# A change to a kernel

A Trainium2 kernel in raw Bass. Each change is traced through the code before it is run; then its result is given, and at the end why.

## The inputs

The reference program's inputs, by name, type and shape:

~~~text
L0_attn_x: float32 [2, 1024, 128]
L0_attn_W_qkv: float32 [128, 384]
L0_attn_b_qkv: float32 [384]
L0_attn_W_proj: float32 [128, 128]
L0_attn_b_proj: float32 [128]
L0_ffn_gate_w: float32 [128, 16]
L0_ffn_gate_b: float32 [16]
L0_ffn_shared_wg: float32 [128, 64]
L0_ffn_shared_wu: float32 [128, 64]
L0_ffn_shared_wd: float32 [64, 128]
L0_ffn_experts_wg: float32 [16, 128, 64]
L0_ffn_experts_wu: float32 [16, 128, 64]
L0_ffn_experts_wd: float32 [16, 64, 128]
~~~

## The kernel

This version passes the check below. Parts that the changes do not touch are left out, as marked.

~~~python
from contextlib import ExitStack
import concourse.bass as bass
# ... lines 3 to 8 stand in the diff
AX_X = mybir.AxisListType.X
P = 128
B, T, C = 2, 1024, 128
H = 16
DH = C // H
NT = B * T // P
TB = T // P
E = 16
I = 64
NCH = E // 2
SLAB = 512
NS = B * T // SLAB
TPS = SLAB // P
EPS = 1e-5
GH = 4
NG = B * H // GH
SPLIT = ((0, 0), (0, 1), (1, 0), (0, 2), (2, 0), (1, 1))
ROWS_D = len(SPLIT) * DH
ROWS_B = 2 * 3 * TB
ROWS_1 = ROWS_D + ROWS_B
ROWS_2 = ROWS_1 + 3
# ... lines 30 to 34 left out
def bf16_parts(a):
    parts, rest = [], np.asarray(a, np.float64)
    for _ in range(3):
# ... lines 38 to 41 left out
def constants():
# ... lines 43 to 52 left out
        for p, part in enumerate(bf16_parts(sl[h] * coef)):
            q[p * TB:(p + 1) * TB, h] = part
        for p, part in enumerate(bf16_parts(-sl[h] * coef * away)):
            q[(3 + p) * TB:(4 + p) * TB, h] = part
    k = np.ones((ROWS_B + 3, T), bf)
    k[0:3 * TB] = np.tile(away * here, (3, 1)).astype(bf)
    k[3 * TB:6 * TB] = np.tile(here, (3, 1)).astype(bf)
# ... lines 60 to 74 left out
class Mem:
    pass
def allocate(nc, ctx):
    m = Mem()
# ... lines 79 to 93 stand in the diff
    m.b_qk = sb("b_qk_s", 2)
    m.stats = sb("stats", NT * 6)
    m.mv = sb("mean_var", NT * 2)
    m.rs = sb("rstd", NT * 4)
    m.max_a = sb("max_off_diagonal", GH * TB)
# ... lines 99 to 114 stand in the diff
    var_eps, sd, r, t = rs[:, 0], rs[:, 1], rs[:, 2], rs[:, 3]
    def on_vector(dve, link):
        for n in range(NT):
            last = dve.bn_stats(st[:, n], m.x[:, n])
        link(last)
        for n in range(NT):
            last = dve.bn_aggr(mv[:, n], st[:, n])
        link(last)
        dve.tensor_scalar(var_eps, mv[:, :, 1], EPS, None, ALU.add).then_inc(var_ready, 1)
        dve.wait_ge(sd_ready, 1)
        link(dve.reciprocal(r, sd))
        link(dve.tensor_tensor(t, r, r, ALU.mult))
        link(dve.tensor_tensor(sd, t, var_eps, ALU.mult))
        link(dve.tensor_scalar(t, sd, -0.5, 1.5, ALU.mult, ALU.add))
        link(dve.tensor_tensor(sd, t, r, ALU.mult))
# ... lines 130 to 135 stand in the diff
        for s in range(NS):
            act.wait_ge(xt_psum, s + 1)
            act.activation(xT[:, s * SLAB:(s + 1) * SLAB], m.ps[:, s * 512:(s + 1) * 512],
                           ACT.Copy).then_inc(xt_ready, 1)
    def on_tensor(pe):
        for s in range(NS):
            for j in range(TPS):
                n = s * TPS + j
# ... lines 144 to 150 stand in the diff
    def __call__(self, ins):
# ... lines 152 to 185 stand in the diff
        shared_ps, out_ps = bank[6], bank[7]
# ... lines 187 to 205 stand in the diff
                if x_in is not None:
                    for s in range(2):
# ... lines 208 to 256 stand in the diff
                if x_in is not None:
                    dve.wait_ge(x_in_s, 32)
# ... lines 259 to 264 stand in the diff
                dve.wait_ge(logits_s, 1)
                dve.tensor_tensor(wts, logit_ps, m.gate_b[:, :].unsqueeze(1).to_broadcast([P, NT, E]),
                                  ALU.add).then_inc(z_s, 1)
                dve.wait_ge(tanh_s, 1)
                link(dve.tensor_scalar(sig[:, :, 0:E], wts, 0.5, 0.5, ALU.mult, ALU.add))
                for n in range(NT):
                    ins = dve.max(top[:, n], sig[:, n, 0:E])
                link(ins)
                link(dve.tensor_copy(two[:, :, 0:2], top[:, :, 0:2]))
                for n in range(NT):
                    ins = dve.match_replace(rep[:, n], two[:, n], sig[:, n], 0.0)
# ... lines 276 to 278 left out
                link(dve.reciprocal(inv, sums))
                link(dve.tensor_tensor(wts, wts, inv.unsqueeze(2).to_broadcast([P, NT, E]), ALU.mult))
                link(dve.tensor_copy(parts[:, :, 0], wts))
                link(dve.tensor_tensor(wts, wts, parts[:, :, 0], ALU.subtract))
# ... lines 283 to 326 stand in the diff
                    ins = pe.transpose(wT_ps[:, n * P:(n + 1) * P],
# ... lines 328 to 378 stand in the diff
        v = m.v[:, :].rearrange("p (b g t k) -> p b g t k", b=B, g=H // GH, t=TB)
        bank = [m.ps[:, b * 512:(b + 1) * 512] for b in range(8)]
# ... lines 381 to 394 stand in the diff
            return parts[:, b, w, k, at:at + SLAB]
        with nc.Block() as block:
            @block.sync
            def _(sp):
                sp.dma_start(w_qkv, d["W_qkv"]).then_inc(w_s, 16)
# ... lines 400 to 419 stand in the diff
            def _(act):
                ln_scalar(act)
                for n, (s, w) in enumerate(order):
                    act.wait_ge(full_s, n + 1)
                    act.activation(part(s, w, 0), rest[n % 2], ACT.Copy).then_inc(p1_s, 1)
                    act.wait_ge(r1_s, n + 1)
                    act.activation(part(s, w, 1), rest[n % 2], ACT.Copy).then_inc(p2_s, 1)
            @block.gpsimd
            def _(pool):
                for n, (s, w) in enumerate(order):
                    pool.wait_ge(p2_s, n + 1)
                    pool.tensor_tensor(part(s, w, 2), rest[n % 2], part(s, w, 1), ALU.subtract).then_inc(p3_s, 1)
            @block.vector
            def _(dve):
# ... lines 434 to 449 left out
                for n in range(NT):
# ... lines 451 to 453 left out
                    dve.tensor_tensor(v[:, b, :, t], v_ps[n // TPS][:, n % TPS * P:(n % TPS + 1) * P].rearrange(
                        "p (g k) -> p g k", g=H // GH), b_v.rearrange("p (g k) -> p g k", g=H // GH),
                        ALU.add).then_inc(vdone_s, 1)
            @block.tensor
            def _(pe):
                ln_tensor(pe)
                pe.wait_ge(xt_ready, NS)
                pe.wait_ge(w_s, 64)
                for n, (s, w) in enumerate(order):
                    pe.matmul(qk_ps[n], w_qkv[:, w * C:(w + 1) * C], xT[:, s * SLAB:(s + 1) * SLAB],
                              start=True, stop=True).then_inc(qk_s, 1)
                for n in range(NT):
                    if n % TPS == 0:
                        pe.wait_ge(full_s, n // TPS + 1)
                    ins = pe.matmul(v_ps[n // TPS][:, n % TPS * P:(n % TPS + 1) * P], xT[:, n * P:(n + 1) * P],
# ... lines 469 to 474 stand in the diff
TILES_IN = [3, 3, 3, 3] + [2] * 10 + [0, 0]
TURN = 3
USES = TILES + 2
# ... lines 478 to 490 stand in the diff
        acc_ps = m.ps[:, 3072:4096]
        parts = m.max_parts[:, :].rearrange("p (k n) -> p k n", k=3)
        recip = m.recip[:, :].rearrange("p (t j) -> p t j", t=TB)
        vinit_s = sem("v_init")
        exp_table_s = sem("decay_exp")
        table_s = sem("decay")
        d_ready_s = sem("double_ready")
        d_free_s = sem("double_free")
        link_s = sem("link")
        parts_s = sem("max_parts")
        rows_s = sem("max_rows")
        score_s = sem("scores")
        exp_s = sem("exp")
        decay_s = sem("decayed")
        pv_s = sem("pv")
        y_s = sem("y")
        vg_s = sem("v_group")
# ... lines 508 to 514 left out
            return USES - 2 if early(g) else USES - 1
        def turn_of(g, n):
            return (start_of(g) + n if early(g) else n) % 2
# ... lines 518 to 524 stand in the diff
                def rows(g):
                    sp.wait_ge(d_free_s, start_of(g) + maxima_use(g) + 1)
                    for k in range(3):
                        sp.dma_start(m.q[ROWS_1 + k:ROWS_1 + k + 1, group_cols(g, 0, GH * T)].rearrange(
                            "o (n t) -> o n t", n=TILES), m.max_rows[k * TILES:(k + 1) * TILES, :]
# ... lines 530 to 536 stand in the diff
                    if last:
                        return
# ... lines 539 to 551 stand in the diff
                pool.memset(m.vcur[:, :], 0.0).then_inc(vinit_s, 1)
                pool.wait_ge(vinit_s, 1)
                pool.memset(v_group[:, :, :, DH:DH + 1], 1.0).then_inc(vinit_s, 1)
                pool.wait_ge(vinit_s, 2)
                def body(g, first):
                    n = 0
                    pool.wait_ge(exp_table_s, 16 * (g + 1))
                    for q in range(QUADS):
                        if q == 1:
                            if not first:
                                pool.wait_ge(pv_s, g * QUADS)
                            pool.tensor_copy(v_group[:, :, :, 0:DH], m.v[:, bass.ts(g, TB * GH * DH)].rearrange(
                                "p (t j k) -> p t j k", t=TB, j=GH)).then_inc(vg_s, 1)
# ... lines 565 to 567 left out
                        at = q // 2 % (TB // 2) * P
# ... lines 569 to 577 left out
            def _(act):
# ... lines 579 to 583 left out
                def body(g, first):
                    for q in range(QUADS):
                        if not first or q >= SLOTS:
                            act.wait_ge(pv_s, g * QUADS + q - SLOTS + 1)
                        for j in range(GH):
                            u = q * GH + j
                            act.wait_ge(score_s, g * UNITS + u + 1)
                            act.activation(probs[:, q % SLOTS, j], score_ps[u % 2], ACT.Exp).then_inc(exp_s, 1)
                        if q == LAG - 1 and not first:
                            result(g - 1)
# ... lines 594 to 601 left out
                def tile(g, t):
                    n = tile_use(g, t)
                    u = start_of(g) + n
                    dve.wait_ge(d_ready_s, u + 1)
                    ps = double[turn_of(g, n)]
                    j = t // TB
                    if t == 0 and not (isinstance(g, int) and g == 0):
                        dve.wait_ge(table_s, 16 * g)
                    if not isinstance(u, int) or u > 1:
                        dve.wait_ge(d_free_s, u - 1)
                    dve.tensor_reduce(m.max_a[:, t:t + 1], ps[:, 0:T - P], AX_X, ALU.max)
                    dve.tensor_tensor_reduce(
                        m.junk[:, turn_of(g, n) * P:(turn_of(g, n) + 1) * P], ps[:, T - P:T],
                        decay[:, j * P:(j + 1) * P], 1.0, -3.0e38, ALU.add, ALU.max,
                        m.max_b[:, t:t + 1]).then_inc(d_free_s, 1)
# ... lines 617 to 645 left out
                def body(g, first, last):
                    t = 0
                    for q in range(QUADS):
                        if q == TURN and last:
                            result(g - 1, start_of(NG), turn_of(NG, 0), split_links(NG) - 1)
                        elif q == TURN and not first:
                            result(g - 1, start_of(g + 1) + RESULTS_AT, turn_of(g + 1, RESULTS_AT),
                                   split_links(g + 1) - 1)
                        if last:
                            continue
                        for _ in range(TILES_IN[q]):
                            tile(g + 1, t)
                            t += 1
                    if not last:
                        split(g + 1)
# ... lines 661 to 670 left out
            def _(pe):
# ... lines 672 to 696 left out
                def result(g, u_group, n):
                    double_free(u_group, n)
                    pe.wait_ge(y_s, 2 * (g + 1))
                    for t in range(TB):
                        ins = pe.transpose(double[turn_of(u_group, n)][:, t * P:(t + 1) * P], m.y[:, t * P:(t + 1) * P],
# ... lines 702 to 711 left out
                def pv(g, q):
                    s, n = divmod(q, 2)
                    if has_diagonal(q):
                        pe.wait_ge(decay_s, g * TB + sum(has_diagonal(x) for x in range(q + 1)))
                    else:
                        pe.wait_ge(exp_s, g * UNITS + (q + 1) * GH)
# ... lines 718 to 721 left out
                    for j in range(GH):
                        ins = pe.matmul(acc_ps[32 * j:32 * (j + 1), n * SLAB:(n + 1) * SLAB], v_group[:, s, j],
                                        probs[:, q % SLOTS, j], start=(s == 0), stop=(s == TB - 1),
                                        skip_group_check=True)
                    ins.then_inc(pv_s, 1)
                def body(g, first, last):
                    t = 0
# ... lines 729 to 734 stand in the diff
                            else:
                                result(g - 1, g + 1, RESULTS_AT)
# ... lines 737 to 756 stand in the diff
                body(0, True, False)
                with pe.Fori(1, NG - 1) as g:
                    body(g, False, False)
                body(NG - 1, False, True)
                for q in range(QUADS - LAG, QUADS):
                    pv(NG - 1, q)
                result(NG - 1, NG, 1)
def project_phase(nc, m):
# ... lines 765 to 772 stand in the diff
            @block.scalar
            def _(act):
                for s in range(NS):
                    act.wait_ge(turned_s, s + 1)
                    act.activation(yT[:, s * SLAB:(s + 1) * SLAB], m.ps[:, s * 512:(s + 1) * 512],
                                   ACT.Copy).then_inc(yt_s, 1)
            @block.vector
            def _(dve):
                for b in range(B):
                    dve.tensor_copy(y[:, b].rearrange("p t g k -> p g t k"), v[:, b]).then_inc(y_s, 1)
                dve.wait_ge(m.proj_loaded, 32)
                dve.tensor_tensor(m.x, m.x, m.b_proj[:, :].unsqueeze(1).to_broadcast([P, NT, C]),
                                  ALU.add).then_inc(bias_s, 1)
                dve.wait_ge(bias_s, 1)
                for s in range(NS):
                    dve.wait_ge(out_s, s + 1)
                    xs = m.x[:, s * TPS:(s + 1) * TPS]
                    dve.tensor_tensor(xs, m.ps[:, (4 + s) * 512:(5 + s) * 512].rearrange("p (n c) -> p n c", n=TPS),
                                      xs, ALU.add).then_inc(x_s, 1)
                dve.wait_ge(x_s, NS)
            @block.tensor
            def _(pe):
                for n in range(NT):
# ... lines 796 to 798 left out
                    ins = pe.transpose(m.ps[:, n * P:(n + 1) * P], y[:, b, t].rearrange("p g k -> p (g k)"),
                                       m.ident[:, :])
                    if n % TPS == TPS - 1:
                        ins.then_inc(turned_s, 1)
                pe.wait_ge(m.proj_loaded, 32)
                for n in range(NT):
                    if n % TPS == 0:
                        pe.wait_ge(yt_s, n // TPS + 1)
                    ins = pe.matmul(m.ps[:, 2048 + n * P:2048 + (n + 1) * P], yT[:, n * P:(n + 1) * P],
                                    m.w_proj[:, :], start=True, stop=True)
                    if n % TPS == TPS - 1:
                        ins.then_inc(out_s, 1)
def build(nc, d, x_in, out, scratch):
    with ExitStack() as ctx:
# ... lines 813 to 819 stand in the diff
        "L0_ffn_gate_b", "L0_ffn_shared_wg", "L0_ffn_shared_wu", "L0_ffn_shared_wd", "L0_ffn_experts_wg",
        "L0_ffn_experts_wu", "L0_ffn_experts_wd"]
def kernel(**inputs):
# ... lines 823 to 827 left out
    for name, a in {**given, **constants()}.items():
        key = f"in_{name}_dram"
# ... lines 830 to 834 left out
    scratch = nc.dram_tensor("parts_dram", (B, 2, 3, C, T), BF16, kind="Internal").ap()
# ... lines 836 to 838 left out
~~~

## The check

Each version is built for the chip and then run in the instruction-level simulator with its race detector on. The run must end, and the outputs must be finite and agree with the reference within bounds. A version can fail by a data race, a semaphore race, a deadlock, NaN or inf, wrong values, a read of memory that it has not written, or a refusal by the build. The simulator fills memory that was never written with NaN and refuses most reads of bytes that still belong to an earlier tile.

## Change 1, to the kernel above

~~~diff
--- before.py
+++ after.py
@@ -3,6 +3,7 @@
 import numpy as np
 from concourse import mybir
 F32 = mybir.dt.float32
+F32R = mybir.dt.float32r
 BF16 = mybir.dt.bfloat16
 ALU = mybir.AluOpType
 ACT = mybir.ActivationFunctionType
@@ -79,15 +80,17 @@
     def sb(name, cols, dt=F32, rows=P):
         return ctx.enter_context(nc.sbuf_tensor(name, [rows, cols], dt))
     m.x = sb("x", NT * C)[:, :].rearrange("p (n c) -> p n c", n=NT)
-    m.q = sb("q_rows", NG * GH * T, BF16)
-    m.k = sb("k_rows", NG * GH * T, BF16)
-    m.pool = sb("pool", 12288)
+    m.q = sb("q_rows", H * T, BF16)
+    m.k = sb("k_rows", H * T, BF16)
+    m.w_gu = [sb(f"w_gate_up_{k}", (2 * NCH + 1) * P, F32R) for k in ("high", "low")]
+    m.w_dn = [sb(f"w_down_{k}", (NCH + 1) * C, F32R) for k in ("high", "low")]
+    m.w_gate = [sb(f"w_route_{k}", E, F32R) for k in ("high", "low")]
+    m.select = sb("select_s", NCH * P, BF16)
     m.v = sb("v_all", NG * TB * GH * DH)
     m.y = sb("y_group", T)
     m.vcur = sb("v_group", TB * GH * VW)
     m.ident = sb("identity_s", P)
     m.ident_bf = sb("identity_bf_s", P, BF16)
-    m.gate_w = sb("gate_w_s", E)
     m.gate_b = sb("gate_b_s", E)
     m.w_proj = sb("w_proj_s", C)
     m.b_proj = sb("b_proj_s", C)
@@ -99,16 +102,18 @@
     m.max_b = sb("max_diagonal", GH * TB)
     m.max_parts = sb("max_parts", 3 * GH * TB, BF16)
     m.max_rows = sb("max_rows", P, BF16)
+    m.decay = sb("decay_s", GH * P)
     m.junk = sb("junk", 2 * P)
     m.recip = sb("recip", TB * GH)
     m.bias_loaded = ctx.enter_context(nc.semaphore("bias_loaded"))
-    m.rows_loaded = [ctx.enter_context(nc.semaphore(f"rows_loaded{b}")) for b in range(B)]
+    m.rows_0 = ctx.enter_context(nc.semaphore("rows_of_group_0"))
+    m.rows = ctx.enter_context(nc.semaphore("rows_of_later_groups"))
     m.decay_loaded = ctx.enter_context(nc.semaphore("decay_loaded"))
     m.proj_loaded = ctx.enter_context(nc.semaphore("proj_loaded"))
     m.ps = ctx.enter_context(nc.psum_tensor("psum", [P, 8 * 512], F32))
     return m
-def layer_norm(m, x_n, xT, sems):
-    link_sem, var_ready, sd_ready, xn_ready, xt_psum, xt_ready = sems
+def layer_norm(m, x_n, xT, xT_low, sems):
+    link_sem, var_ready, sd_ready, xn_ready, xt_psum, xt_ready, low_ready = sems
     st = m.stats[:, :].rearrange("p (n c) -> p n c", n=NT)
     mv = m.mv[:, :].rearrange("p (n c) -> p n c", n=NT)
     rs = m.rs[:, :].rearrange("p (k n) -> p k n", k=4)
@@ -130,6 +135,12 @@
         for n in range(NT):
             dve.tensor_scalar(x_n[:, n], m.x[:, n], mv[:, n, 0:1], sd[:, n:n + 1],
                               ALU.subtract, ALU.mult).then_inc(xn_ready, 1)
+    def low_on_vector(dve):
+        for s in range(NS):
+            cols = slice(s * SLAB, (s + 1) * SLAB)
+            dve.wait_ge(xt_ready, s + 1)
+            dve.tensor_tensor(xT_low[:, cols], m.ps[:, s * 512:(s + 1) * 512], xT[:, cols].bitcast(F32),
+                              ALU.subtract).then_inc(low_ready, 1)
     def on_scalar(act):
         act.wait_ge(var_ready, 1)
         act.activation(sd, var_eps, ACT.Sqrt).then_inc(sd_ready, 1)
@@ -144,7 +155,7 @@
                 pe.wait_ge(xn_ready, n + 1)
                 last = pe.transpose(m.ps[:, n * P:(n + 1) * P], x_n[:, n], m.ident[:, :])
             last.then_inc(xt_psum, 1)
-    return on_vector, on_scalar, on_tensor
+    return on_vector, low_on_vector, on_scalar, on_tensor
 class Chain:
     def __init__(self, eng, sem):
         self.eng, self.sem, self.done = eng, sem, 0
@@ -152,34 +163,32 @@
         self.done += 1
         ins.then_inc(self.sem, 1)
         self.eng.wait_ge(self.sem, self.done)
+PARTS2 = ((0, 0), (0, 1), (1, 0))
+DOWN_LAG = 2
 def ffn_phase(nc, m, name, d, x_in, x_out):
     with ExitStack() as ctx:
         def sem(what):
             return ctx.enter_context(nc.semaphore(f"{name}_{what}"))
-        pool = m.pool[:, :]
-        cut = [0]
-        def take(cols):
-            cut[0] += cols
-            return pool[:, cut[0] - cols:cut[0]]
-        w_gate = take(E * I).rearrange("p (c k) -> p c k", c=NCH)
-        w_up = take(E * I).rearrange("p (c k) -> p c k", c=NCH)
-        w_sh = take(2 * I)
-        w_down = take((NCH + 1) * C).rearrange("p (c k) -> p c k", c=NCH + 1)
-        select = take(NCH * P // 2).bitcast(BF16)
-        x_n = take(NT * C).rearrange("p (n c) -> p n c", n=NT)
-        xT = take(NT * P)
-        wT = take(NT * P // 2).bitcast(BF16)
-        sig = take(NT * 24).rearrange("p (n e) -> p n e", n=NT)
-        rep = take(NT * 24).rearrange("p (n e) -> p n e", n=NT)
-        top = take(NT * 8).rearrange("p (n e) -> p n e", n=NT)
-        two = take(NT * 8).rearrange("p (n e) -> p n e", n=NT)
-        sums = take(NT)
-        inv = take(NT)
-        wts = take(NT * E).rearrange("p (n e) -> p n e", n=NT)
-        parts = take(NT * 3 * E // 2).bitcast(BF16).rearrange("p (n k e) -> p n k e", n=NT, k=3)
+        def sb(what, cols, dt=F32):
+            return ctx.enter_context(nc.sbuf_tensor(f"{name}_{what}_s", [P, cols], dt))[:, :]
+        x_n = sb("x_n", NT * C).rearrange("p (n c) -> p n c", n=NT)
+        xT = [sb(f"xT_{k}", NT * P, F32R) for k in ("high", "low")]
+        wT = sb("wT", NT * P, BF16)
+        sig = sb("sigmoid", NT * 24).rearrange("p (n e) -> p n e", n=NT)
+        rep = sb("replaced", NT * 24).rearrange("p (n e) -> p n e", n=NT)
+        top = sb("top", NT * 8).rearrange("p (n e) -> p n e", n=NT)
+        two = sb("two", NT * 8).rearrange("p (n e) -> p n e", n=NT)
+        sums = sb("sums", NT)
+        inv = sb("inv", NT)
+        wts = sb("wts", NT * E).rearrange("p (n e) -> p n e", n=NT)
+        parts = sb("parts", NT * 3 * E, BF16).rearrange("p (n k e) -> p n k e", n=NT, k=3)
+        hid = [sb(f"hid{k}", SLAB) for k in range(3)]
+        hid_parts = [[sb(f"hid_{k}{c}", SLAB, F32R) for c in range(NCH + 1)] for k in ("high", "low")]
         th = [m.v[:, s * SLAB:(s + 1) * SLAB] for s in range(3)]
-        hid = [m.y[:, 0:SLAB], m.y[:, SLAB:2 * SLAB], m.v[:, 3 * SLAB:4 * SLAB]]
         silu, gated = m.vcur[:, 0:SLAB], m.vcur[:, SLAB:2 * SLAB]
+        raw_sh, raw_sd, raw_route = m.y[:, 0:2 * I], m.y[:, P:P + C], m.y[:, 2 * P:2 * P + E]
+        raws = [(m.v[:, :], m.w_gu, 0, 2 * NCH * P), (raw_sh, m.w_gu, 2 * NCH * P, P),
+                (m.vcur[:, :], m.w_dn, 0, NCH * C)]
         ps = m.ps
         bank = [ps[:, b * 512:(b + 1) * 512] for b in range(8)]
         gate_ps, up_ps, wt_ps = bank[0:2], bank[2:4], bank[4:6]
@@ -187,19 +196,21 @@
         logit_ps = bank[7][:, 0:NT * E].rearrange("p (n e) -> p n e", n=NT)
         wT_ps = ps[0:3 * E, 4 * 512:6 * 512].bitcast(BF16)
         x_in_s, const_s, route_s, weights_s = sem("x_in"), sem("const"), sem("route"), sem("weights")
+        high_s, low_s = sem("weights_high"), sem("weights_low")
         link_s = sem("link")
-        ln = [link_s, sem("var"), sem("sd"), sem("xn"), sem("xt_psum"), sem("xt")]
-        xt_ready = ln[5]
+        ln = [link_s, sem("var"), sem("sd"), sem("xn"), sem("xt_psum"), sem("xt"), sem("xt_low")]
+        xt_ready, xt_low = ln[5], ln[6]
         logits_s, z_s, tanh_s = sem("logits"), sem("z"), sem("tanh")
         parts_s, wt_psum_s, wt_s = sem("parts"), sem("wt_psum"), sem("wt")
         gu_s = sem("gate_up")
         th_s = sem("tanh_gate")
         hid_s = sem("hidden")
+        hidh_s, hidl_s = sem("hidden_high"), sem("hidden_low")
         down_s = sem("down")
         x_s = sem("x_new")
         store_s = sem("store")
-        ln_vector, ln_scalar, ln_tensor = layer_norm(m, x_n, xT, ln)
-        last = NS - 1
+        ln_vector, ln_low, ln_scalar, ln_tensor = layer_norm(m, x_n, xT[0], xT[1], ln)
+        N = NCH + 1
         with nc.Block() as block:
             @block.sync
             def _(sp):
@@ -208,49 +219,95 @@
                         sp.dma_start(m.x[:, s * NT // 2:(s + 1) * NT // 2],
                                      x_in[:, s * NT // 2:(s + 1) * NT // 2]).then_inc(x_in_s, 16)
                     sp.dma_start(m.ident[:, :], d["identity"]).then_inc(const_s, 16)
+                    sp.dma_start(raw_route, d["gate_w"]).then_inc(route_s, 16)
+                    sp.dma_start(m.gate_b[:, :], d["gate_b"].partition_broadcast(P)).then_inc(route_s, 16)
                     sp.dma_start(m.ident_bf[:, :], d["identity_bf"]).then_inc(const_s, 16)
-                    sp.dma_start(m.gate_w[:, :], d["gate_w"]).then_inc(route_s, 16)
-                    sp.dma_start(m.gate_b[:, :], d["gate_b"].partition_broadcast(P)).then_inc(route_s, 16)
-                sp.dma_start(select[0:3 * E], d["select"]).then_inc(weights_s, 16)
-                sp.dma_start(w_gate.rearrange("p c (e i) -> p (c e) i", e=2),
-                             d["experts_wg"].rearrange("e d i -> d e i")).then_inc(weights_s, 16)
-                sp.dma_start(w_up.rearrange("p c (e i) -> p (c e) i", e=2),
-                             d["experts_wu"].rearrange("e d i -> d e i")).then_inc(weights_s, 16)
-                sp.dma_start(w_sh[:, 0:I], d["shared_wg"]).then_inc(weights_s, 16)
-                sp.dma_start(w_sh[:, I:2 * I], d["shared_wu"]).then_inc(weights_s, 16)
-                sp.dma_start(w_down[:, 0:NCH], d["experts_wd"].rearrange("(c e) i d -> (e i) c d", e=2)
-                             ).then_inc(weights_s, 16)
-                sp.dma_start(w_down[0:I, NCH], d["shared_wd"]).then_inc(weights_s, 16)
-                if x_in is not None:
-                    for b in range(B):
-                        sp.dma_start(m.q[ROWS_D:ROWS_1, b * H * T:(b + 1) * H * T], d["q_bias"]
-                                     ).then_inc(m.bias_loaded, 16)
-                        sp.dma_start(m.k[ROWS_D:ROWS_2, b * H * T:(b + 1) * H * T].rearrange(
-                            "p (h t) -> p h t", h=H), d["k_bias"].unsqueeze(1).to_broadcast([ROWS_B + 3, H, T])
-                                     ).then_inc(m.bias_loaded, 16)
+                    gate_up = m.v[:, :].rearrange("p (w e i) -> p w e i", w=2, e=E)
+                    for w, key in enumerate(("experts_wg", "experts_wu")):
+                        sp.dma_start(gate_up[:, w], d[key].rearrange("e d i -> d e i")).then_inc(weights_s, 16)
+                    sp.dma_start(raw_sh[:, 0:I], d["shared_wg"]).then_inc(weights_s, 16)
+                    sp.dma_start(raw_sh[:, I:2 * I], d["shared_wu"]).then_inc(weights_s, 16)
+                    sp.dma_start(m.vcur[:, :].rearrange("p (c k) -> p c k", c=NCH),
+                                 d["experts_wd"].rearrange("(c e) i d -> (e i) c d", e=2)).then_inc(weights_s, 16)
+                    sp.dma_start(raw_sd[0:I], d["shared_wd"]).then_inc(weights_s, 16)
+                    sp.dma_start(m.select[0:3 * E, :], d["select"]).then_inc(weights_s, 16)
+                    sp.dma_start(m.q[ROWS_D:ROWS_1, :], d["q_bias"]).then_inc(m.bias_loaded, 16)
+                    sp.dma_start(m.k[ROWS_D:ROWS_2, :].rearrange("p (h t) -> p h t", h=H),
+                                 d["k_bias"].unsqueeze(1).to_broadcast([ROWS_B + 3, H, T])
+                                 ).then_inc(m.bias_loaded, 16)
                 if x_out is not None:
                     for s in range(NS):
                         sp.wait_ge(x_s, s + 1)
                         sp.dma_start(x_out[:, s * TPS:(s + 1) * TPS],
                                      m.x[:, s * TPS:(s + 1) * TPS]).then_inc(store_s, 16)
                     sp.wait_ge(store_s, 16 * NS)
+            @block.gpsimd
+            def _(pool):
+                if x_in is not None:
+                    pool.wait_ge(high_s, 1)
+                    pool.tensor_tensor(m.w_gate[1][:, :], raw_route, m.w_gate[0][:, :].bitcast(F32),
+                                       ALU.subtract).then_inc(low_s, 1)
+                    for n, (raw, part, at, size) in enumerate(raws):
+                        pool.wait_ge(high_s, n + 2)
+                        pool.tensor_tensor(part[1][:, at:at + size], raw, part[0][:, at:at + size].bitcast(F32),
+                                           ALU.subtract).then_inc(low_s, 1)
+                    pool.wait_ge(high_s, len(raws) + 2)
+                    pool.tensor_tensor(m.w_dn[1][0:I, NCH * C:N * C], raw_sd[0:I],
+                                       m.w_dn[0][0:I, NCH * C:N * C].bitcast(F32),
+                                       ALU.subtract).then_inc(low_s, 1)
+                def slab(s, first):
+                    for c in range(N):
+                        n = s * N + c
+                        rows = slice(0, P) if c < NCH else slice(0, I)
+                        if not first:
+                            pool.wait_ge(down_s, n - N + 1)
+                        pool.wait_ge(hidh_s, n + 1)
+                        pool.tensor_tensor(hid_parts[1][c][rows], hid[c % 3][rows],
+                                           hid_parts[0][c][rows].bitcast(F32), ALU.subtract).then_inc(hidl_s, 1)
+                slab(0, True)
+                with pool.Fori(1, NS) as s:
+                    slab(s, False)
             @block.scalar
             def _(act):
+                if x_in is not None:
+                    act.wait_ge(route_s, 32)
+                    act.activation(m.w_gate[0][:, :], raw_route, ACT.Copy).then_inc(high_s, 1)
                 ln_scalar(act)
+                if x_in is not None:
+                    act.wait_ge(weights_s, 16 * 7)
+                    for raw, part, at, size in raws:
+                        act.activation(part[0][:, at:at + size], raw, ACT.Copy).then_inc(high_s, 1)
+                    act.activation(m.w_dn[0][0:I, NCH * C:N * C], raw_sd[0:I], ACT.Copy).then_inc(high_s, 1)
                 act.wait_ge(z_s, 1)
                 act.activation(wts, wts, ACT.Tanh, scale=0.5).then_inc(tanh_s, 1)
                 for s in range(2):
                     act.wait_ge(wt_psum_s, s + 1)
                     act.activation(wT[0:3 * E, s * 1024:(s + 1) * 1024],
                                    wT_ps[:, s * 1024:(s + 1) * 1024], ACT.Copy).then_inc(wt_s, 1)
-                def slab(s):
-                    for c in range(NCH + 1):
-                        act.wait_ge(gu_s, s * (NCH + 1) + c + 1)
-                        rows = slice(0, P) if c < NCH else slice(0, I)
-                        gate = gate_ps[c % 2] if c < NCH else shared_ps[rows]
-                        act.activation(th[c % 3][rows], gate, ACT.Tanh, scale=0.5).then_inc(th_s, 1)
-                with act.Fori(0, NS) as s:
-                    slab(s)
+                def tanh(s, c):
+                    act.wait_ge(gu_s, s * N + c + 1)
+                    rows = slice(0, P) if c < NCH else slice(0, I)
+                    gate = gate_ps[c % 2] if c < NCH else shared_ps[rows]
+                    act.activation(th[c % 3][rows], gate, ACT.Tanh, scale=0.5).then_inc(th_s, 1)
+                def high(s, c, first):
+                    n = s * N + c
+                    rows = slice(0, P) if c < NCH else slice(0, I)
+                    if not first:
+                        act.wait_ge(down_s, n - N + 1)
+                    act.wait_ge(hid_s, n + 1)
+                    act.activation(hid_parts[0][c][rows], hid[c % 3][rows], ACT.Copy).then_inc(hidh_s, 1)
+                def slab(s, first, last):
+                    for c in range(N):
+                        if c + 1 < N:
+                            tanh(s, c + 1)
+                        elif not last:
+                            tanh(s + 1, 0)
+                        high(s, c, first)
+                tanh(0, 0)
+                slab(0, True, False)
+                with act.Fori(1, NS - 1) as s:
+                    slab(s, False, False)
+                slab(NS - 1, False, True)
             @block.vector
             def _(dve):
                 link = Chain(dve, link_s)
@@ -259,6 +316,7 @@
                 ln_vector(dve, link)
                 dve.memset(sig, -1.0)
                 link(dve.memset(two, -1.0))
+                ln_low(dve)
                 link(dve.scalar_tensor_tensor(m.x, x_n, 0.5, m.x, ALU.mult, ALU.add))
                 if x_in is not None:
                     dve.wait_ge(route_s, 32)
@@ -283,44 +341,52 @@
                 link(dve.tensor_copy(parts[:, :, 1], wts))
                 dve.tensor_tensor(parts[:, :, 2], wts, parts[:, :, 1], ALU.subtract).then_inc(parts_s, 1)
                 base = link.done
-                def slab(s):
-                    for c in range(NCH + 1):
-                        n = s * (NCH + 1) + c
-                        k = base + s * (2 * NCH + 1) + 2 * c
-                        dve.wait_ge(th_s, n + 1)
-                        shared = c == NCH
-                        rows = slice(0, I) if shared else slice(0, P)
-                        gate = shared_ps[rows] if shared else gate_ps[c % 2]
-                        dve.scalar_tensor_tensor(silu[rows], th[c % 3][rows], 1.0, gate,
-                                                 ALU.add, ALU.mult).then_inc(link_s, 1)
-                        dve.wait_ge(link_s, k + 1)
-                        if c >= 3:
-                            dve.wait_ge(down_s, n - 2)
-                        if shared:
-                            dve.scalar_tensor_tensor(hid[c % 3][rows], silu[rows], 0.25, shared_ps[I:2 * I],
-                                                     ALU.mult, ALU.mult).then_inc(hid_s, 1)
-                            continue
-                        dve.tensor_tensor(gated, silu, up_ps[c % 2], ALU.mult).then_inc(link_s, 1)
-                        dve.wait_ge(link_s, k + 2)
-                        dve.tensor_tensor(hid[c % 3], gated, wt_ps[c % 2], ALU.mult).then_inc(hid_s, 1)
-                    dve.wait_ge(down_s, (s + 1) * (NCH + 1))
+                def chunk(s, c):
+                    n = s * N + c
+                    k = base + s * (2 * NCH + 1) + 2 * c
+                    dve.wait_ge(th_s, n + 1)
+                    shared = c == NCH
+                    rows = slice(0, I) if shared else slice(0, P)
+                    gate = shared_ps[rows] if shared else gate_ps[c % 2]
+                    dve.scalar_tensor_tensor(silu[rows], th[c % 3][rows], 1.0, gate,
+                                             ALU.add, ALU.mult).then_inc(link_s, 1)
+                    dve.wait_ge(link_s, k + 1)
+                    if not isinstance(s, int) or n >= 3:
+                        dve.wait_ge(hidl_s, n - 2)
+                    if shared:
+                        dve.scalar_tensor_tensor(hid[c % 3][rows], silu[rows], 0.25, shared_ps[I:2 * I],
+                                                 ALU.mult, ALU.mult).then_inc(hid_s, 1)
+                        return
+                    dve.tensor_tensor(gated, silu, up_ps[c % 2], ALU.mult).then_inc(link_s, 1)
+                    dve.wait_ge(link_s, k + 2)
+                    dve.tensor_tensor(hid[c % 3], gated, wt_ps[c % 2], ALU.mult).then_inc(hid_s, 1)
+                def update(s):
+                    dve.wait_ge(down_s, (s + 1) * N)
                     xs = m.x[:, bass.ts(s, TPS)]
                     dve.tensor_tensor(xs, out_ps.rearrange("p (n c) -> p n c", n=TPS), xs,
                                       ALU.add).then_inc(x_s, 1)
-                with dve.Fori(0, NS) as s:
-                    slab(s)
+                def slab(s, first):
+                    for c in range(N):
+                        chunk(s, c)
+                        if c == DOWN_LAG and not first:
+                            update(s - 1)
+                slab(0, True)
+                with dve.Fori(1, NS) as s:
+                    slab(s, False)
+                update(NS - 1)
             @block.tensor
             def _(pe):
                 if x_in is not None:
                     pe.wait_ge(const_s, 32)
                 ln_tensor(pe)
                 if x_in is not None:
-                    pe.wait_ge(route_s, 32)
+                    pe.wait_ge(low_s, 1)
                 for n in range(NT):
                     if n % TPS == 0:
-                        pe.wait_ge(xt_ready, n // TPS + 1)
-                    ins = pe.matmul(logit_ps[:, n], xT[:, n * P:(n + 1) * P], m.gate_w[:, :],
-                                    start=True, stop=True)
+                        pe.wait_ge(xt_low, n // TPS + 1)
+                    for k, (a, b) in enumerate(PARTS2):
+                        ins = pe.matmul(logit_ps[:, n], xT[b][:, n * P:(n + 1) * P], m.w_gate[a][:, :],
+                                        start=(k == 0), stop=(k == 2))
                 ins.then_inc(logits_s, 1)
                 pe.wait_ge(parts_s, 1)
                 for n in range(NT):
@@ -328,51 +394,73 @@
                                        parts[:, n].rearrange("p k e -> p (k e)"), m.ident_bf[:, :])
                     if n % (NT // 2) == NT // 2 - 1:
                         ins.then_inc(wt_psum_s, 1)
+                def product(out, n_weights, s):
+                    for k, (a, b) in enumerate(PARTS2):
+                        ins = pe.matmul(out, m.w_gu[a][:, n_weights * P:(n_weights + 1) * P],
+                                        xT[b][:, bass.ts(s, SLAB)], start=(k == 0), stop=(k == 2))
+                    return ins
                 def products(s, c):
-                    moving = xT[:, bass.ts(s, SLAB)]
                     if c == NCH:
-                        pe.matmul(shared_ps, w_sh, moving, start=True, stop=True).then_inc(gu_s, 1)
+                        product(shared_ps, 2 * NCH, s).then_inc(gu_s, 1)
                         return
-                    pe.matmul(gate_ps[c % 2], w_gate[:, c], moving, start=True, stop=True)
-                    pe.matmul(up_ps[c % 2], w_up[:, c], moving, start=True, stop=True)
-                    pe.matmul(wt_ps[c % 2], select[0:3 * E, c * P:(c + 1) * P],
+                    product(gate_ps[c % 2], c, s)
+                    product(up_ps[c % 2], NCH + c, s)
+                    pe.matmul(wt_ps[c % 2], m.select[0:3 * E, c * P:(c + 1) * P],
                               wT[0:3 * E, bass.ts(s, SLAB)], start=True, stop=True).then_inc(gu_s, 1)
                 def down(s, c):
-                    pe.wait_ge(hid_s, s * (NCH + 1) + c + 1)
+                    pe.wait_ge(hidl_s, s * N + c + 1)
                     rows = slice(0, P) if c < NCH else slice(0, I)
                     for j in range(TPS):
-                        ins = pe.matmul(out_ps[:, j * P:(j + 1) * P], hid[c % 3][rows, j * P:(j + 1) * P],
-                                        w_down[rows, c], start=(c == 0 and j == 0), stop=(c == NCH),
-                                        skip_group_check=True)
+                        for k, (a, b) in enumerate(PARTS2):
+                            ins = pe.matmul(out_ps[:, j * P:(j + 1) * P],
+                                            hid_parts[b][c][rows, j * P:(j + 1) * P],
+                                            m.w_dn[a][rows, c * C:(c + 1) * C],
+                                            start=(c == 0 and j == 0 and k == 0), stop=(c == NCH and k == 2),
+                                            skip_group_check=True)
                     ins.then_inc(down_s, 1)
-                def slab(s, more):
-                    for c in range(NCH + 1):
+                def slab(s, first, last):
+                    for c in range(N):
                         nxt = c + 2
                         if nxt <= NCH:
                             if nxt < NCH:
-                                pe.wait_ge(hid_s, s * (NCH + 1) + nxt - 1)
+                                pe.wait_ge(hid_s, s * N + nxt - 1)
                             products(s, nxt)
-                        elif more:
-                            pe.wait_ge(hid_s, s * (NCH + 1) + NCH - 1 + nxt - NCH - 1)
-                            products(s + 1, nxt - NCH - 1)
-                        down(s, c)
-                    if more:
-                        pe.wait_ge(x_s, s + 1)
-                pe.wait_ge(weights_s, 16 * 7)
+                        elif not last:
+                            pe.wait_ge(hid_s, s * N + NCH - 1 + nxt - N)
+                            products(s + 1, nxt - N)
+                        if c >= DOWN_LAG:
+                            if c == DOWN_LAG and not first:
+                                pe.wait_ge(x_s, s)
+                            down(s, c - DOWN_LAG)
+                        elif not first:
+                            down(s - 1, c - DOWN_LAG + N)
+                if x_in is not None:
+                    pe.wait_ge(low_s, len(raws) + 2)
                 pe.wait_ge(wt_s, 2)
                 for c in range(2):
                     products(0, c)
-                with pe.Fori(0, NS - 1) as s:
-                    slab(s, True)
-                slab(NS - 1, False)
+                slab(0, True, False)
+                with pe.Fori(1, NS - 1) as s:
+                    slab(s, False, False)
+                slab(NS - 1, False, True)
+                for c in range(N - DOWN_LAG, N):
+                    down(NS - 1, c)
+def load_rows(eng, m, scratch, g, slot, done):
+    b = 0 if isinstance(g, int) and g < H // GH else 1
+    for w, rows in enumerate((m.q, m.k)):
+        for n, which in enumerate(SPLIT):
+            channels = scratch[b, w, which[w]][bass.ts(slot, GH * DH)]
+            eng.dma_start(rows[n * DH:(n + 1) * DH, bass.ts(slot, GH * T)].rearrange("p (h t) -> p h t", h=GH),
+                          channels.rearrange("(h e) t -> e h t", e=DH)).then_inc(done, 16)
 def qkv_phase(nc, m, d, scratch):
     with ExitStack() as ctx:
         def sem(what):
             return ctx.enter_context(nc.semaphore(f"qkv_{what}"))
-        x_n = m.pool[:, 0:2048].rearrange("p (n c) -> p n c", n=NT)
-        xT = m.pool[:, 2048:4096]
-        parts = m.pool[:, 4096:10240].bitcast(BF16).rearrange("p (b w k t) -> p b w k t", b=B, w=2, k=3)
-        decay = m.pool[:, 10240:10240 + GH * P]
+        def sb(what, cols, dt=F32):
+            return ctx.enter_context(nc.sbuf_tensor(f"qkv_{what}_s", [P, cols], dt))[:, :]
+        x_n = sb("x_n", NT * C).rearrange("p (n c) -> p n c", n=NT)
+        xT = sb("xT", NT * P)
+        parts = sb("parts", B * 2 * 3 * T, BF16).rearrange("p (b w k t) -> p b w k t", b=B, w=2, k=3)
         w_qkv = m.vcur[:, 0:3 * C]
         b_v = m.vcur[:, 3 * C:4 * C]
         rest = [m.y[:, 0:SLAB], m.y[:, SLAB:2 * SLAB]]
@@ -381,14 +469,14 @@
         qk_ps = bank[4:8] + bank[0:4]
         v_ps = bank[4:8]
         link_s = sem("link")
-        ln = [link_s, sem("var"), sem("sd"), sem("xn"), sem("xt_psum"), sem("xt")]
+        ln = [link_s, sem("var"), sem("sd"), sem("xn"), sem("xt_psum"), sem("xt"), None]
         xt_ready = ln[5]
         w_s, qk_s, v_s = sem("weights"), sem("qk_psum"), sem("v_psum")
         full_s = sem("full")
         p1_s, r1_s, p2_s, p3_s = sem("part1"), sem("rest1"), sem("part2"), sem("part3")
         vdone_s = sem("v_sbuf")
         stored = [sem(f"stored{b}") for b in range(B)]
-        ln_vector, ln_scalar, ln_tensor = layer_norm(m, x_n, xT, ln)
+        ln_vector, _, ln_scalar, ln_tensor = layer_norm(m, x_n, xT, None, ln)
         order = [(s, w) for s in range(NS) for w in range(2)]
         def part(s, w, k):
             b, at = s * SLAB // T, s * SLAB % T
@@ -400,20 +488,17 @@
                 sp.dma_start(b_v, d["b_qkv"][2 * C:3 * C].partition_broadcast(P)).then_inc(w_s, 16)
                 for w in range(2):
                     sp.dma_start(m.b_qk[:, w:w + 1], d["b_qkv"][w * C:(w + 1) * C].unsqueeze(1)).then_inc(w_s, 16)
-                sp.dma_start(decay, d["decay"][:, 0:GH * P]).then_inc(m.decay_loaded, 16)
+                sp.dma_start(m.decay[:, :], d["decay"][:, 0:GH * P]).then_inc(m.decay_loaded, 16)
                 for b in range(B):
                     sp.wait_ge(p3_s, (b + 1) * len(order) // B)
                     for w in range(2):
                         for k in range(3):
                             sp.dma_start(scratch[b, w, k], parts[:, b, w, k]).then_inc(stored[b], 16)
-                    sp.wait_ge(stored[b], 16 * 6)
-                    for w, rows in enumerate((m.q, m.k)):
-                        for slot, which in enumerate(SPLIT):
-                            sp.dma_start(
-                                rows[slot * DH:(slot + 1) * DH, b * H * T:(b + 1) * H * T].rearrange(
-                                    "p (h t) -> p h t", h=H),
-                                scratch[b, w, which[w]].rearrange("(h e) t -> e h t", e=DH)
-                            ).then_inc(m.rows_loaded[b], 16)
+                    if b == 0:
+                        sp.wait_ge(stored[b], 16 * 6)
+                        for g in range(H // GH):
+                            load_rows(sp, m, scratch, g, g, m.rows if g else m.rows_0)
+                sp.wait_ge(stored[1], 16 * 6)
                 sp.dma_start(m.w_proj[:, :], d["W_proj"]).then_inc(m.proj_loaded, 16)
                 sp.dma_start(m.b_proj[:, :], d["b_proj"].partition_broadcast(P)).then_inc(m.proj_loaded, 16)
             @block.scalar
@@ -469,6 +554,7 @@
                                     w_qkv[:, 2 * C:3 * C], start=True, stop=True)
                     if n % TPS == TPS - 1:
                         ins.then_inc(v_s, 1)
+ROW_INCS = 16 * 2 * len(SPLIT)
 QUADS = 2 * TB
 UNITS = QUADS * GH
 TILES = GH * TB
@@ -478,13 +564,15 @@
 RESULTS_AT = sum(TILES_IN[:TURN])
 LAG = 2
 SLOTS = 4
-def attention_phase(nc, m, d):
+def attention_phase(nc, m, d, scratch):
     with ExitStack() as ctx:
         def sem(what):
             return ctx.enter_context(nc.semaphore(f"att_{what}"))
-        probs = m.pool[:, 0:SLOTS * GH * SLAB].rearrange("p (s j t) -> p s j t", s=SLOTS, j=GH)
-        decay = m.pool[:, 10240:10240 + GH * P]
-        decay_exp = m.pool[:, 8192:8192 + GH * P]
+        def sb(what, cols, dt=F32):
+            return ctx.enter_context(nc.sbuf_tensor(f"att_{what}_s", [P, cols], dt))[:, :]
+        probs = sb("probs", SLOTS * GH * SLAB).rearrange("p (s j t) -> p s j t", s=SLOTS, j=GH)
+        decay = m.decay[:, :]
+        decay_exp = sb("decay_exp", GH * P)
         v_group = m.vcur[:, :].rearrange("p (t j k) -> p t j k", t=TB, j=GH)
         double = [m.ps[:, 0:1024], m.ps[:, 1024:2048]]
         score_ps = [m.ps[:, 2048:2560], m.ps[:, 2560:3072]]
@@ -518,7 +606,7 @@
         def has_diagonal(q):
             return q // 2 // (TB // 2) == q % 2
         def group_cols(g, start, size):
-            return bass.ds(g * (GH * T) + start, size)
+            return bass.ds((g & 3) * (GH * T) + start, size)
         with nc.Block() as block:
             @block.sync
             def _(sp):
@@ -530,7 +618,7 @@
                         ).then_inc(rows_s, 16)
                 def table_of(name, g):
                     return d[name][:, bass.ds(g * (GH * P), GH * P)]
-                def body(g, first, last):
+                def body(g, first, last, more_rows):
                     if not first:
                         sp.wait_ge(decay_s, g * TB)
                     sp.dma_start(decay_exp, table_of("decay_exp", g)).then_inc(exp_table_s, 16)
@@ -539,13 +627,15 @@
                     sp.wait_ge(d_free_s, start_of(g + 1) + maxima_use(g + 1))
                     sp.dma_start(decay, table_of("decay", g + 2)).then_inc(table_s, 16)
                     rows(g + 1)
+                    if more_rows:
+                        sp.wait_ge(m.rows, ROW_INCS * (g + 3))
+                        sp.wait_ge(score_s, (g + 1) * UNITS)
+                        load_rows(sp, m, scratch, g + H // GH, g, m.rows)
                 sp.wait_ge(d_free_s, maxima_use(0))
                 sp.dma_start(decay, table_of("decay", 1)).then_inc(table_s, 16)
                 rows(0)
-                body(0, True, False)
-                with sp.Fori(1, NG - 1) as g:
-                    body(g, False, False)
-                body(NG - 1, False, True)
+                for g in range(NG):
+                    body(g, g == 0, g == NG - 1, g < NG - H // GH)
                 sp.wait_ge(table_s, NG * 16)
             @block.gpsimd
             def _(pool):
@@ -729,6 +819,10 @@
                     for q in range(QUADS):
                         if q == 0:
                             pe.wait_ge(rows_s, 48 * (g + 1))
+                            if first:
+                                pe.wait_ge(m.rows, ROW_INCS * 3)
+                            elif not last:
+                                pe.wait_ge(m.rows, ROW_INCS * (g + 1))
                         if q == TURN and not first:
                             if last:
                                 result(g - 1, NG, 0)
@@ -737,20 +831,19 @@
                         todo = 0 if last else TILES_IN[q]
                         for j in range(GH):
                             scores(g, q, j)
-                            if j % 2 == 1 or j == 0 and todo == 3:
-                                if t < TILES and todo > 0 and not last:
-                                    tile(g + 1, t)
-                                    t += 1
-                                    todo -= 1
-                        if q >= LAG:
-                            pv(g, q - LAG)
-                        elif not first:
-                            pv(g - 1, QUADS - LAG + q)
+                            if j == 2:
+                                if q >= LAG:
+                                    pv(g, q - LAG)
+                                elif not first:
+                                    pv(g - 1, QUADS - LAG + q)
+                            elif todo > 0:
+                                tile(g + 1, t)
+                                t += 1
+                                todo -= 1
                         if q == QUADS - 2 and not last:
                             maxima(g + 1)
-                pe.wait_ge(m.bias_loaded, 16 * 2 * B)
-                for b in range(B):
-                    pe.wait_ge(m.rows_loaded[b], 16 * 2 * len(SPLIT))
+                pe.wait_ge(m.bias_loaded, 16 * 2)
+                pe.wait_ge(m.rows_0, ROW_INCS)
                 for t in range(TILES):
                     tile(0, t)
                 maxima(0)
@@ -765,8 +858,9 @@
     with ExitStack() as ctx:
         def sem(what):
             return ctx.enter_context(nc.semaphore(f"proj_{what}"))
-        yT = m.pool[:, 0:NT * P]
-        y = m.pool[:, NT * P:2 * NT * P].rearrange("p (b t g k) -> p b t g k", b=B, g=H // GH, t=TB)
+        yT = ctx.enter_context(nc.sbuf_tensor("yT_s", [P, NT * P], F32))[:, :]
+        y = ctx.enter_context(nc.sbuf_tensor("y_tiles_s", [P, NT * P], F32))[:, :].rearrange(
+            "p (b t g k) -> p b t g k", b=B, g=H // GH, t=TB)
         v = m.v[:, :].rearrange("p (b g t k) -> p b g t k", b=B, g=H // GH, t=TB)
         y_s, turned_s, yt_s, out_s, bias_s, x_s = sem("y"), sem("turned"), sem("yT"), sem("out"), sem("bias"), sem("x")
         with nc.Block() as block:
@@ -813,7 +907,7 @@
         m = allocate(nc, ctx)
         ffn_phase(nc, m, "ffn1", d, x_in, None)
         qkv_phase(nc, m, d, scratch)
-        attention_phase(nc, m, d)
+        attention_phase(nc, m, d, scratch)
         project_phase(nc, m)
         ffn_phase(nc, m, "ffn2", d, None, out)
 _INS = ["L0_attn_x", "L0_attn_W_qkv", "L0_attn_b_qkv", "L0_attn_W_proj", "L0_attn_b_proj", "L0_ffn_gate_w",
~~~

### Trace

1. The hunks in order.
- `F32R` is added.
- `allocate`: `m.q`, `m.k` go to `H*T`; `m.pool`, `m.gate_w` go; `w_gu`, `w_dn`, `w_gate`, `select`, `decay` come; `rows_0` and `rows` replace `rows_loaded`.
- `layer_norm`: `low_on_vector`, with `low_ready`.
- `ffn_phase`: own buffers, high/low parts, Pool splits, Act one `tanh` ahead, downs lag by 2, `update` inside the next slab.
- `load_rows`, and `qkv_phase` with own buffers, loading groups 0 to 3.
- Attention: `g & 3` slots, Sync unrolled and loading groups 4 to 7, PE order of `pv` and `tile`.
- `project_phase`: own `yT`, `y`.

2. Space. Persistent bytes per partition: x 8192, q and k 65536, w_gu 17408, w_dn 9216, w_gate 128, select 2048, v 8192, y 4096, vcur 4096 (NCH*C columns are read from it), and the identities, biases, statistics and decay about 6.5 KB: 125448. FFN: x_n 8192, xT 16384, wT 4096, routing 6784, hid 6144, hid_parts 18*2048 = 36864: 78464. The sum is 203912 against about 212,800 usable. It fits with about 9 KB to spare.

3. Weight split. `weights_s` gets 2+2+1+1+1 = 7 DMAs, and Act waits for 112. `high_s` runs route 1, raws 2, 3, 4, shared down 5. Pool waits 1, then `n + 2` = 2, 3, 4, then 5, so `low_s` ends at 5, and PE waits for `len(raws) + 2` = 5. `select` has no wait of its own on PE, but `high_s` 2 follows `weights_s` 112, and `low_s` follows that. Do `th`, `silu` or `hid` overwrite raw bytes early? `th` lies in `m.v`, and its first write needs `gu_s` 1, after `low_s` 5. That closes it. FFN2 reads the same persistent tensors, which nobody rewrites.

4. Columns. `gate_up` is w, e, i = 2*16*64 = 2048: gate chunk c is block c, up is 8+c, shared is block 16. `w_dn` block 8 is written on rows 0:64 and read on `rows` = 0:64. These match.

5. Low part of xT. DVE waits `xt_ready` s+1 and reads bank s from PSUM (one PSUM input, legal) and xT from SBUF. Act may then read bank s+1, a different bank. Banks 0 to 3 are next written by `products`, after PE waited for `xt_low` 4 in the logits loop. Pool reads only SBUF. Both matmul operands are F32R, and every one is written by an F32R-output instruction.

6. FFN loops, n = 9s + c. PE at slab 0, c=0: `hid_s` 1, products(0,2). c=2: products(0,4), down(0,0). c=7: `hid_s` 7, products(1,0), whose bank 0 was last used by chunk 6. c=8: `hid_s` 8, products(1,1). Slab 1: c=0 gives down(0,7), c=1 down(0,8), c=2 waits `x_s` 1 and then down(1,0). DVE gives `x_s` 1 after chunk(1,2), which needs products(1,2), issued at c=0. No cycle. The last downs 7 and 8 follow the last slab, and `update(3)` waits for `down_s` 36.

7. Act: tanh(n+1), then high(n). tanh(n+1) needs products(n+1), which waits at most for hid(n-1). high(n) in later slabs waits for `down_s` n-8, that is down(n-9), issued seven PE steps earlier. `th` n+1 overwrites n-2, and high(n-1) has already waited for hid(n-1). `hid[c % 3]`: DVE waits `hidl_s` n-2, so chunk n-3 has been read by both Act and Pool. Pool's low buffer also waits for down(n-9). All close.

8. Is `silu` safe across slabs? Before, DVE ended a slab with a wait on `down_s`. Now the shared `hid` op of (s,8) reads `silu[0:64]`, and chunk (s+1,0) writes `silu` after only `th_s`. tanh(s+1,0) is issued before high(s,8), so it does not imply that hid(s,8) finished. This is a write after read between adjacent DVE instructions. The Trainium skill, on VectorE, says the queue is strict FIFO and that a held-back next op normally starts only once the pipe empties; it warns of read-after-write on the same engine and does not name write-after-read. The earlier instruction reads ahead of the later one's writes in the stream, so values are right. Whether the detector objects is not shown; a residual risk.

9. PSUM accumulation in `down`: start only at c=0, j=0, k=0 clears bank 7; the other j overwrite clear columns and then add, as the PSUM page of the Trainium skill describes. In `logit_ps` each n finishes its three products before the next start. Bank 7 is read by `update(s-1)` before down(s,0), through `x_s`.

10. `load_rows`: 2*6 DMAs of 16 give 192 = `ROW_INCS`. Group g uses slot g, and group 4+g uses slot g of batch 1; 32 channels per slot match. `rows_0` reaches 192, `rows` 576 after group 3, and 192*g after group g. PE waits: body 0 for 576, body 1 for 384 (already passed), body 3 for 768 = group 4, body 6 for 1344 = group 7. Sync waits `ROW_INCS * (g + 3)` before each load, so only one group is in flight and counts cannot mix. `bias_loaded` has two DMAs, 32.

11. Overwriting slot g: Sync waits `score_s` (g+1)*`UNITS`, so all scores of g are done, and the tiles of g ran earlier on PE, which completes in order. Maximum rows of group 4 are written in body 3, after body 0 waited for group 0's scores; group 7's in body 6, after body 3's wait. Scratch of batch 1 is complete through `stored[1]` 96. Can Sync's wait starve someone? Before it, body g has issued `decay_exp` g, decay g+2 and `rows(g + 1)`, all that group g and the next tiles need. `decay_exp` g+1 is merely later. No cycle. Body 6 reads decay table 8, as the loop did before; the array's size is left out, while `table_s` ends at 8*16 as expected.

12. PE order: `pv` at j=2, tiles at j=0, 1, 3; with `TILES_IN` at most 3, all 32 are issued. scores(q,2) needs exp(q,0), which needs pv(q-4), issued at q-2. At q=1 pv(g-1,15) is issued, Act's result follows, and pv(g,0) comes at q=2. Scores (2,0) and (2,1) do not need that result; (2,2) needs exp(2,0), which Act does after the result, whose inputs are already issued. No deadlock.

13. The remaining phases use fresh buffers inside contexts: qkv passes None for the low part and never calls that function; project's two 8 KB tensors fit.

14. No certain fault appears. The riskiest new access is the load of group g+4 into the slot of group g, closed by `sp.wait_ge(score_s, (g + 1) * UNITS)`. The `silu` reuse across slabs is the main residual doubt, then the F32R rules and rounding. The forecast is a pass.

Verdict before the run: it passes the check (chance of passing: 70 in 100).

### Result

The version failed with a data race.

~~~text
RaceCondition: Single-core race (core 0)
WRITE(v_group) without proper synchronization with prior op READ(v_group) which is DVE instruction #130, but this WRITE is only synchronized with DVE instructions through #129.
Prior Instruction I-558 : DVE TensorScalarPtr wait:S[ffn1_hidden_low]>=6 out=[dt.float32@ffn1_hid2_s_set:[[512, 64], [1, 512]]] in=[dt.float32@v_group_set:[[1024, 64], [1, 512]], 0.25, dt.float32@psum_set+265216:[[4096, 64], [1, 512]]] op0=AluOpType.mult reverse0=False op1=AluOpType.mult reverse1=False apply_transpose=False is_tensor_scalar_addr=False is_scalar_tensor_tensor=True is_tensor_tensor_scan=False negate_second_output=False  update:S[ffn1_hidden]++1
Current Instruction I-569 : DVE TensorScalarPtr wait:S[ffn1_tanh_gate]>=R[DVE_tmp_566] out=[dt.float32@v_group_set:[[1024, 128], [1, 512]]] in=[dt.float32@v_all_set:[[2048, 128], [1, 512]], 1, dt.float32@psum_set:[[4096, 128], [1, 512]]] op0=AluOpType.add reverse0=False op1=AluOpType.mult reverse1=False apply_transpose=False is_tensor_scalar_addr=False is_scalar_tensor_tensor=True is_tensor_tensor_scan=False negate_second_output=False  update:S[ffn1_link]++1
~~~

## Trying a fix

Step 8 found it: I-558 is the shared `hid` op of chunk (0,8), its `ffn1_hidden_low` >= 6 being `n - 2`; I-569 is chunk (1,0)'s `silu` write into `v_group`, which is `m.vcur`. DVE queue order does not satisfy the detector; the write needs `hid_s` 9.

~~~diff
--- before.py
+++ after.py
@@ -367,4 +367,6 @@
                                       ALU.add).then_inc(x_s, 1)
                 def slab(s, first):
+                    if not first:
+                        dve.wait_ge(hid_s, s * N)
                     for c in range(N):
                         chunk(s, c)
~~~

At entry to slab s, `hid_s` reaches `s * N` exactly when chunk (s-1,8) completes, so its `silu` read precedes the new write in every slab and in both FFN calls. DVE itself makes those increments earlier in its queue, so the wait cannot deadlock, and later increments follow the wait. No memory is added. Within a slab the `link_s` waits already protect `silu` and `gated`. Attention's reordered waits were possibly not yet reached by the run; they carry the remaining risk. Chance of passing: 76 in 100.

The patched version passed the check.

The run confirms that waiting for `hid_s` at `s * N` orders the shared chunk's read before the next slab's write, and that nothing else in the check fails; the patched version was not run on a chip. The wait names that read itself and gives up only the chance to start chunk 0 before the read completes. `dve.wait_ge(hid_s, n + 1)` before the shared branch's `return` should give the same order; that form was not run.

## Why change 1 failed

The message gives the rule for this pair: program order on VectorE alone does not order a read before a later write. The old kernel ended every slab with `dve.wait_ge(down_s, (s + 1) * (NCH + 1))`, which implied the shared read.

On a chip the harm is unclear (not run): the Trainium skill's VectorE page measures stale data for a read after a write on one engine, while the pair here is a read followed by a write.

The trace in hindsight. Step 8 reached the exact pair and judged it wrongly: it called the values right and left the detector's answer as a residual risk. It rested on "The earlier instruction reads ahead of the later one's writes in the stream, so values are right". That inferred an ordering from FIFO issue, although the check also fails a version for accesses that nothing orders, whatever the values.

The step had already noted the removed `down_s` wait and that `tanh(s+1,0)` does not imply hid(s,8), so no ordering edge was left. The printed code showed the need as well: chunks 0 to 7 wait for `link_s` at `k + 2` after the op that reads `silu`, while the shared branch increments only `hid_s` and returns.

Step 14 then ranked this as the main residual doubt and said that no certain fault appears. Step 7's account of buffer reuse holds, but does not cover `silu`.

To carry over. When a software-pipelining change moves or removes a wait at the end of a loop body, list every single buffer that crosses the iteration boundary and find a semaphore path from its last read to its next write, even when both are on VectorE. For this checker, VectorE queue order alone is not such a path.
